# A change to a kernel

A Trainium2 kernel in raw Bass. Each change is traced through the code before it is run; then its result is given, and at the end why.

## The inputs

The reference program's inputs, by name, type and shape:

~~~text
x: float32 [4, 512, 512]
ctx_2048: float32 [4, 64, 512]
mask_BxS2_ik0: int32 [4, 64]
g_xattn: float32 [1]
g_ffn: float32 [1]
L0_xattn_Wq: float32 [512, 512]
L0_xattn_bq: float32 [512]
L0_xattn_Wk: float32 [512, 512]
L0_xattn_bk: float32 [512]
L0_xattn_Wv: float32 [512, 512]
L0_xattn_bv: float32 [512]
L0_xattn_Wo: float32 [512, 512]
L0_xattn_bo: float32 [512]
L0_xattn_ln_gamma: float32 [512]
L0_xattn_ln_beta: float32 [512]
L0_xattn_residual_scale: float32 []
L0_ffn_gate_weight: float32 [8, 512]
L0_ffn_gate_up_proj: float32 [8, 2048, 512]
L0_ffn_down_proj: float32 [8, 512, 1024]
~~~

## The kernel

This version passes the check below. Parts that the changes do not touch are left out, as marked.

~~~python
import concourse.bass as bass
from concourse import mybir
from contextlib import ExitStack
ALU = mybir.AluOpType
ACT = mybir.ActivationFunctionType
AX = mybir.AxisListType
F32 = mybir.dt.float32
F32R = mybir.dt.float32r
I32 = mybir.dt.int32
F16 = mybir.dt.float16
P = 128
H = 512
KC = H // P
NB = 4
S = 512
TT = S // P
NT = NB * TT
TOK = NB * S
T = 64
CT = (NB + 1) * T
NH, HD = 16, 32
PAIRS = NH // 2
E = 8
I = 1024
TOPK = 2
GU = 4
DH = 2
PW = 4 * 512
IC = I // P
MAXT = TOK * TOPK // P + E - 1
V_ORDER = (3, 0, 1, 2)
SLOTT = MAXT + 3
EPS = 1e-5
INV_SCALE = float(HD) ** -0.5
CLIP = 50.0 / INV_SCALE
NEG_BIG = -3.0e38
HW = H + E
LO_ROW = 32
RING = 4
def flamingo_gated_block(nc, x, ctx_t, mask, w_attn, b_cols, b_rows, gates, gate_t, w_exp, out):
    st = ExitStack()
    with st:
        def sb(name, shape, dt=F32, scope=st):
            return scope.enter_context(nc.sbuf_tensor(name, shape, dt))
        def sem(name):
            return st.enter_context(nc.semaphore(name))
        bank = [st.enter_context(nc.psum_tensor(f"bank{i}", [P, 512], F32)) for i in range(8)]
        h_dram = nc.dram_tensor("h_rows", [TOK + P, HW], F32).ap()
# ... lines 49 to 73 left out
        pa = ExitStack()
        o_un = sb("o_un", [P, KC, S], F32, pa)
        sc = sb("sc", [P, 2, S], F32, pa)
        ex = sb("ex", [P, 2, S], F32, pa)
        o_hi = sb("o_hi", [P, KC, S], F32R, pa)
        o_lo = sb("o_lo", [P, KC, S], F32R, pa)
        dh = sb("dh", [P, TT, H], F32, pa)
        xr = sb("xr", [P, TT, H], F32, pa)
        w_hi = sb("w_hi", [P, 2, KC, H], F32R, pa)
        w_lo = sb("w_lo", [P, 2, KC, H], F32R, pa)
        kvw = ExitStack()
        wk_hi, wk_lo, wv_hi, wv_lo = (sb(n, [P, KC, H], F32R, kvw) for n in ("wk_hi", "wk_lo", "wv_hi", "wv_lo"))
        kvw.close()
        xt_hi = sb("xt_hi", [P, KC, S], F32R, pa)
        xt_lo = sb("xt_lo", [P, KC, S], F32R, pa)
        q_hi = sb("q_hi", [P, KC, S], F32R, pa)
        q_lo = sb("q_lo", [P, KC, S], F32R, pa)
        cts = ExitStack()
        c_hi = sb("c_hi", [P, KC, CT], F32R, cts)
        c_lo = sb("c_lo", [P, KC, CT], F32R, cts)
        cts.close()
        ex_hi = sb("ex_hi", [P, RING, S], F32R, pa)
        ex_lo = sb("ex_lo", [P, RING, S], F32R, pa)
        ht = sb("ht", [P, 2, KC, P], F32, pa)
        k_all = sb("k_all", [P, KC, NB * T], F32, pa)
        crs = ExitStack()
        c_raw = sb("c_raw", [P, KC, CT], F32, crs)
        crs.close()
        v_all = sb("v_all", [P, NB + 1, H], F32, pa)
# ... lines 103 to 108 left out
        bo_two = sb("bo_two", [P, H], F32R, pa)
# ... lines 110 to 116 left out
        rows = sb("rows", [P, 4, H], F32, pa)
# ... lines 118 to 138 left out
        raw = sb("raw", [P, GU + DH, PW], F32, pe_)
# ... lines 140 to 187 left out
        def f32(ap):
            return ap.bitcast(F32)
        wload = [sem(f"attn_weights{w}_loaded") for w in range(4)]
        cload, xload, rload, crload, setup = (sem(n) for n in
            ("constants_loaded", "x_loaded", "residual_loaded", "context_loaded", "pool_setup"))
# ... lines 193 to 197 left out
        c_h, c_l, kv_mm, kv_sb, k_h, k_l, v_h, v_l = (sem(n) for n in
            ("context_hi", "context_lo", "kv_product", "kv_biased", "k_hi_placed", "k_lo_placed",
             "v_hi_placed", "v_lo_placed"))
# ... lines 201 to 211 left out
        bo_done = sem("delta_bias_split")
# ... lines 213 to 226 left out
        block = st.enter_context(nc.Block())
        def product3(eng, psum, a_hi, a_lo, b_hi, b_lo, n=KC, first=True, last=True):
            for k in range(n):
                for j, (a, b) in enumerate(((a_hi, b_hi), (a_hi, b_lo), (a_lo, b_hi))):
                    mm = eng.matmul(psum, a(k), b(k), start=(first and k == 0 and j == 0),
                                    stop=(last and k == n - 1 and j == 2))
            return mm
        weight_halves = ((wk_hi[:, :, :], wk_lo[:, :, :]), (wv_hi[:, :, :], wv_lo[:, :, :]),
                         (w_hi[:, 0, :, :], w_lo[:, 0, :, :]), (w_hi[:, 1, :, :], w_lo[:, 1, :, :]))
        def h_bank(t, tail):
            return bank[t % 2 + (4 if tail and t >= 2 else 0)]
        def v_heads(n, q, g):
            v = v_all[g * T:g * T + T, bass.ds(n + 1 - g, 1), :].rearrange("p o (m a d) -> p (o m) a d", m=KC, a=4)
            return v[:, :, 2 * q + g, :]
        def plain(eng):
            eng.wait_ge(wload[0], 16)
        @block.sync
        def _(sp):
            sp.sem_inc(x1_store, 16 * TT)
            sp.sem_inc(h_store, 16 * TT)
            sp.dma_start(c_raw[:, :, :], ctx_t).then_inc(crload, 16)
            for w in range(2):
                sp.dma_start(raw[:, w, :], w_attn[w]).then_inc(wload[w], 16)
            sp.dma_start(xs[:, :, :], x_b[0]).then_inc(xload, 16)
            for w in range(2, 4):
                sp.dma_start(raw[:, w, :], w_attn[w]).then_inc(wload[w], 16)
            def stores(n):
                for t in range(TT):
                    sp.wait_ge(x1_done, n * TT + t + 1)
                    sp.dma_start(out_rows[n * TT + t], xr[:, t, :]).then_inc(x1_store, 16)
                    sp.wait_ge(h_done, n * TT + t + 1)
                    sp.dma_start(h_rows[n * TT + t], dh[:, t, :]).then_inc(h_store, 16)
            def batch(b, back, front):
                if front:
                    sp.wait_ge(hs_done, b * TT + TT)
                    sp.dma_start(xs[:, :, :], x_b[b + 1]).then_inc(xload, 16)
                if back:
                    stores(b - 1)
                sp.wait_ge(x1_store, (b + 1) * 16 * TT)
                sp.dma_start(xr[:, :, :], x_b[b]).then_inc(rload, 16)
            batch(0, False, True)
            with sp.Fori(1, NB - 1) as b:
                batch(b, True, True)
            batch(NB - 1, True, False)
            sp.wait_ge(o_l, NT)
            sp.wait_ge(e_l, NB * PAIRS)
            for p in range(2):
                sp.dma_start(raw[:, p, :], w_exp[0, p]).then_inc(raw_in[p], 16)
            sp.wait_ge(d_mm, NT)
            for p in range(2, GU):
                sp.dma_start(raw[:, p, :], w_exp[0, p]).then_inc(raw_in[p], 16)
            stores(NB - 1)
            sp.wait_ge(x1_store, 16 * (NT + TT))
            sp.wait_ge(h_store, 16 * (NT + TT))
            sp.wait_ge(lg_done, TT + NT)
            for p in range(GU, GU + DH):
                sp.dma_start(raw[:, p, :], w_exp[0, p]).then_inc(raw_in[p], 16)
            sp.wait_ge(cw_ready, 1)
            sp.dma_start(h_cw, cw[:, :, :]).then_inc(cw_store, 16)
            sp.wait_ge(gath, 16)
            with sp.Fori(1, E) as e:
                for p in range(GU):
                    sp.wait_ge(gu_split, (e - 1) * GU + p + 1)
                    sp.dma_start(raw[:, p, :], w_exp[e, p]).then_inc(raw_in[p], 16)
                for p in range(DH):
                    sp.wait_ge(dn_split, (e - 1) * DH + p + 1)
                    sp.dma_start(raw[:, GU + p, :], w_exp[e, GU + p]).then_inc(raw_in[GU + p], 16)
        @block.vector
        def _(dve):
# ... lines 296 to 298 left out
            dve.wait_ge(c_h, 1)
            dve.tensor_tensor(c_lo[:, :, :], c_raw[:, :, :], f32(c_hi[:, :, :]), ALU.subtract).then_inc(c_l, 1)
            def split_weight(w):
                hi, lo = (a.rearrange("p k n -> p (k n)") for a in weight_halves[w])
                dve.wait_ge(w_hi_done, w + 1)
                if w == 3:
                    dve.scalar_tensor_tensor(out=lo, in0=raw[:, w, :], scalar=tg[:, 2:3], in1=f32(hi),
                                             op0=ALU.mult, op1=ALU.subtract).then_inc(w_lo_done, 1)
                else:
                    dve.tensor_tensor(lo, raw[:, w, :], f32(hi), ALU.subtract).then_inc(w_lo_done, 1)
            def ln_statistics(n, tiles=range(TT)):
                for t in tiles:
                    if t == 0:
                        dve.wait_ge(xload, (n + 1) * 16)
                    bn = dve.bn_stats(st_a[:, t, :], xs[:, t, :])
                if TT - 1 not in tiles:
                    return
                bn.then_inc(ln_stats, 1)
                plain(dve)
                dve.wait_ge(ln_stats, n + 1)
                for t in range(TT):
                    bn = dve.bn_aggr(mv_a[:, t, :], st_a[:, t, :])
                bn.then_inc(ln_mean, 1)
                dve.wait_ge(ln_mean, n + 1)
                dve.tensor_scalar(mn_a[:, :], mv_a[:, :, 0], -1.0, None, ALU.mult)
                dve.tensor_scalar(ve_a[:, :], mv_a[:, :, 1], EPS, None, ALU.add).then_inc(ln_var, 1)
            def x_low(n, k):
                dve.wait_ge(xt_h, n * KC + k + 1)
                dve.tensor_tensor(xt_lo[:, k, :], bank[k % 2][:, :], f32(xt_hi[:, k, :]),
                                  ALU.subtract).then_inc(xt_l, 1)
            def q_low(n, m):
                dve.wait_ge(q_h, n * KC + m + 1)
                dve.scalar_tensor_tensor(out=q_lo[:, m, :], in0=bank[2 + m % 2][:, :], scalar=bcol[:, 0, m:m + 1],
                                         in1=f32(q_hi[:, m, :]), op0=ALU.add, op1=ALU.subtract).then_inc(q_l, 1)
            def k_low(n):
                for g in range(4):
                    r = slice(g * HD, g * HD + HD)
                    c = slice((g % 2) * T, (g % 2) * T + T)
                    dve.wait_ge(k_h, n * 4 + g + 1)
                    dve.tensor_tensor(kbd_lo[r, :, c], k_all[r, :, bass.ds(n * T, T)], f32(kbd_hi[r, :, c]),
                                      ALU.subtract).then_inc(k_l, 1)
            def v_low(n):
                for i in range(4):
                    q, g = i // 2, i % 2
                    r = slice(g * T, g * T + T)
                    dve.wait_ge(v_h, n * 4 + i + 1)
                    dve.tensor_tensor(vbd_lo[r, :, q, 2 * q + g, :], v_heads(n, q, g),
                                      f32(vbd_hi[r, :, q, 2 * q + g, :]), ALU.subtract).then_inc(v_l, 1)
            def invert_sums(n):
                dve.wait_ge(den_c, n + 1)
                dve.reciprocal(rden[:, :], den[:, :]).then_inc(den_r, 1)
                dve.wait_ge(den_r, n + 1)
                dve.tensor_scalar(r_two[0:LO_ROW + NH, :], rden[:, :], 1.0, None, ALU.mult).then_inc(r_h, 1)
                dve.wait_ge(r_h, n + 1)
                dve.tensor_tensor(r_two[2 * LO_ROW:3 * LO_ROW + NH, :], rden[:, :], f32(r_two[0:LO_ROW + NH, :]),
                                  ALU.subtract).then_inc(r_l, 1)
            def normalise(n, m):
                dve.wait_ge(r_mm, n * KC + m + 1)
                dve.wait_ge(o_ev, n * KC + m + 1)
                dve.tensor_tensor(o_un[:, m, :], bank[m % 2][:, :], o_un[:, m, :], ALU.mult).then_inc(o_nd, 1)
            def update_and_residual(n, u, r):
                if r is not None:
# ... lines 361 to 363 left out
                    dve.scalar_tensor_tensor(out=xr[:, r, :], in0=dh[:, r, :], scalar=rs[:, r:r + 1],
                                             in1=xr[:, r, :], op0=ALU.mult, op1=ALU.add).then_inc(x1_done, 1)
                    dve.wait_ge(x1_done, n * TT + r + 1)
                    dve.bn_stats(st6h[:, r, :], xr[:, r, :]).then_inc(hstats, 1)
# ... lines 368 to 374 left out
                if r is not None:
                    dve.wait_ge(hmean, n * TT + r + 1)
                    dve.tensor_scalar(veh[:, r:r + 1], mvh[:, r, 1:2], EPS, None, ALU.add).then_inc(hvar, 1)
                if u is not None:
                    plain(dve)
                    dve.wait_ge(dstats, n * TT + u + 1)
                    dve.bn_aggr(mv[:, u, :], st6[:, u, :]).then_inc(dmean, 1)
                    dve.wait_ge(dmean, n * TT + u + 1)
                    dve.tensor_scalar(ve[:, u:u + 1], mv[:, u, 1:2], EPS, None, ALU.add).then_inc(dvar, 1)
                    dve.wait_ge(h_store, (n + 1) * 16 * TT)
                    dve.scalar_tensor_tensor(out=dh[:, u, :], in0=bank[2 + u % 2][:, :], scalar=mv[:, u, 0:1],
                                             in1=rows[:, 2, :], op0=ALU.subtract, op1=ALU.mult).then_inc(dgam, 1)
            def keep_logits(n, t):
                dve.wait_ge(lg_mm, n * TT + t + 1)
                dve.tensor_copy(logits[:, bass.ds(n * TT + t, 1), :].rearrange("p a e -> p (a e)"),
                                h_bank(t, True)[:, 0:E]).then_inc(lg_done, 1)
            def clip(b, s, first=False):
                dve.wait_ge(s_mm, b * PAIRS + s + 1)
                if not first:
                    dve.wait_ge(s_exp, b * PAIRS + s - 1)
                dve.tensor_scalar(sc[:, s % 2, :], bank[4 + s % 2][:, :], lim[:, bass.ds(b, 1)], -CLIP,
                                  ALU.min, ALU.max).then_inc(s_clip, 1)
            def batch(b, back, front):
                if back:
                    for m in range(KC):
                        normalise(b - 1, m)
                clip(b, 2)
                clip(b, 3)
                if front:
                    ln_statistics(b + 1)
                if back:
                    update_and_residual(b - 1, 0, None)
                clip(b, 4)
                clip(b, 5)
                if back:
                    update_and_residual(b - 1, 1, 0)
                    update_and_residual(b - 1, 2, 1)
                if front and back:
                    x_low(b + 1, 0)
                    x_low(b + 1, 1)
                clip(b, 6)
                clip(b, 7)
                if front:
                    if not back:
                        x_low(b + 1, 0)
                        x_low(b + 1, 1)
                    x_low(b + 1, 2)
                    x_low(b + 1, 3)
                if back:
                    update_and_residual(b - 1, 3, 2)
                    update_and_residual(b - 1, None, 3)
                if front:
                    k_low(b + 1)
                    q_low(b + 1, 0)
                invert_sums(b)
                if front:
                    q_low(b + 1, 1)
                    clip(b + 1, 0)
                    clip(b + 1, 1)
                    v_low(b + 1)
                    q_low(b + 1, 2)
                    q_low(b + 1, 3)
                if not back:
                    split_weight(3)
            split_weight(0)
            split_weight(1)
            ln_statistics(0)
            dve.wait_ge(cload, 80)
            dve.tensor_scalar(tg[:, 2:3], gsc[:, 2:3], 0.0, 0.3, ALU.max, ALU.min).then_inc(dset, 1)
            dve.tensor_scalar(lim[:, :], mask_sb[:, :], 0.5, 2.0 * CLIP, ALU.is_gt, ALU.mult).then_inc(dset, 1)
            dve.wait_ge(dset, 2)
            dve.wait_ge(gates_ready, 1)
            dve.tensor_scalar(lim[:, :], lim[:, :], -CLIP, None, ALU.add).then_inc(dset, 1)
            dve.tensor_scalar(rows[:, 1, :], rows[:, 1, :], tg[:, 2:3], None, ALU.mult).then_inc(dset, 1)
            dve.tensor_scalar(rows[:, 2:4, :], rows[:, 2:4, :], tg[:, 0:1], None, ALU.mult).then_inc(dset, 1)
            dve.wait_ge(dset, 5)
            dve.wait_ge(setup, 22)
            dve.tensor_scalar(bo_two[0:1, :], rows[0:1, 1, :], 1.0, None, ALU.mult).then_inc(bo_done, 1)
            dve.tensor_scalar(bo_two[LO_ROW:LO_ROW + 1, :], rows[LO_ROW:LO_ROW + 1, 1, :], 1.0, None,
                              ALU.mult).then_inc(bo_done, 1)
            dve.wait_ge(bo_done, 2)
            dve.tensor_tensor(bo_two[LO_ROW:LO_ROW + 1, :], rows[LO_ROW:LO_ROW + 1, 1, :],
                              f32(bo_two[LO_ROW:LO_ROW + 1, :]), ALU.subtract).then_inc(bo_done, 1)
            dve.wait_ge(kv_mm, 1)
            for h in range(2):
                dve.tensor_tensor(k_all[:, 2 * h:2 * h + 2, :], bank[6 + h][:, :].rearrange("p (k t) -> p k t", k=2),
                                  bcol[:, 1, 2 * h:2 * h + 2].unsqueeze(2).to_broadcast([P, 2, NB * T]),
                                  ALU.add).then_inc(kv_sb, 1)
            def v_bias(i, places):
                dve.wait_ge(kv_mm, i + 2)
                for place in places:
                    dve.tensor_tensor(v_all[:, place, :], bank[2 + (place - 1) % NB][:, :], rows[:, 0, :],
                                      ALU.add).then_inc(kv_sb, 1)
            v_bias(0, (NB, 0))
            x_low(0, 0)
            x_low(0, 1)
            split_weight(2)
            v_bias(1, (1,))
            x_low(0, 2)
            x_low(0, 3)
            v_bias(2, (2,))
            k_low(0)
            v_low(0)
            v_bias(3, (3,))
            q_low(0, 0)
            q_low(0, 1)
            clip(0, 0, True)
            clip(0, 1, True)
            q_low(0, 2)
            q_low(0, 3)
            batch(0, False, True)
            with dve.Fori(1, NB - 1) as b:
                batch(b, True, True)
            batch(NB - 1, True, False)
            normalise(NB - 1, 0)
            for m in range(KC):
                if m < KC - 1:
                    normalise(NB - 1, m + 1)
                dve.wait_ge(o_h, (NB - 1) * KC + m + 1)
                dve.tensor_tensor(o_lo[:, m, :], o_un[:, m, :], f32(o_hi[:, m, :]), ALU.subtract).then_inc(o_l, 1)
            for t in range(TT + 1):
                update_and_residual(NB - 1, t if t < TT else None, t - 1 if t > 0 else None)
            for t in range(TT):
                keep_logits(NB - 1, t)
            def split_lo(dst, hi, p, done):
                dve.tensor_tensor(dst.rearrange("p k n -> p (k n)"), raw[:, p, :],
                                  f32(hi.rearrange("p k n -> p (k n)")), ALU.subtract).then_inc(done, 1)
            def first_gu(p):
                dve.wait_ge(gu_hi, p + 1)
                split_lo(g_lo[:, p, :, :], g_hi[:, p, :, :], p, gu_split)
            step = [0]
            def link(ins):
                step[0] += 1
                ins.then_inc(rt, 1)
                dve.wait_ge(rt, step[0])
            def bc(ap):
                return ap.to_broadcast(NE3)
            dve.wait_ge(rt_pool, 12)
            dve.wait_ge(lg_done, TT + NT)
            def bc(ap):
                return ap.to_broadcast(NE3)
            def choose(c, lg, m):
                link(dve.tensor_reduce(m[:, :, 0], lg, AX.X, ALU.max))
                link(dve.tensor_tensor(eq[:, :, :], lg, bc(m[:, :, :]), ALU.is_equal))
                link(dve.scalar_tensor_tensor(out=tmp3[:, :, :], in0=eq[:, :, :], scalar=-float(E),
                                              in1=iota_e[:, :, :], op0=ALU.mult, op1=ALU.add))
                link(dve.tensor_reduce(i1[:, :, 0], tmp3[:, :, :], AX.X, ALU.min))
                link(dve.tensor_tensor(oh[:, c, :, :], iota_e2[:, :, :], bc(i1[:, :, :]), ALU.is_equal))
# ... lines 523 to 582 left out
            dve.tensor_tensor(gt_lo[:, :, :].rearrange("p k n -> p (k n)"), bank[6][:, :],
                              f32(gt_hi[:, :, :].rearrange("p k n -> p (k n)")), ALU.subtract).then_inc(gt_l, 1)
            first_gu(1)
            first_gu(2)
            first_gu(3)
            used = dve.value_load(n_tiles[0:1, 0:1], min_val=1, max_val=MAXT)
            with dve.Fori(0, used) as g:
# ... lines 590 to 592 left out
                def hidden_lo(p):
                    dve.wait_ge(hd_h, g * GU + p + 1)
                    dve.tensor_tensor(hd_lo[:, 2 * p:2 * p + 2, :].rearrange("p k n -> p (k n)"),
                                      bank[4 + p % 2][:, 0:256],
                                      f32(hd_hi[:, 2 * p:2 * p + 2, :].rearrange("p k n -> p (k n)")),
                                      ALU.subtract).then_inc(hd_l, 1)
                def next_lo(p):
                    dve.wait_ge(gu_hi, expert * GU + GU + p + 1)
                    split_lo(g_lo[:, p, :, :], g_hi[:, p, :, :], p, gu_split)
                def down_lo(p):
                    dve.wait_ge(dn_h, expert * DH + p + 1)
                    split_lo(dn_lo[:, p, :, :], dn_hi[:, p, :, :], GU + p, dn_split)
                with dve.If(first):
                    down_lo(0)
                for p in range(GU):
                    dve.wait_ge(silu_done, g * GU + p + 1)
                    dve.tensor_tensor(hid[:, p, :], silu[:, p, :], bank[p][:, 256:512], ALU.mult).then_inc(hid_done, 1)
                    if p >= 2:
                        hidden_lo(p - 2)
# ... lines 612 to 620 left out
                dve.tensor_tensor(gt_lo[:, :, :].rearrange("p k n -> p (k n)"), bank[6][:, :],
                                  f32(gt_hi[:, :, :].rearrange("p k n -> p (k n)")), ALU.subtract).then_inc(gt_l, 1)
                with dve.If(last):
                    next_lo(2)
                    next_lo(3)
        @block.gpsimd
        def _(pool):
            pool.memset(ident[:, :], 0.0).then_inc(setup, 1)
            pool.wait_ge(setup, 1)
            pool.affine_select(out=ident[:, :], in_=ident[:, :], compare_op=ALU.not_equal, fill=1.0,
                               base=0, pattern=[[-1, P]], channel_multiplier=1).then_inc(setup, 1)
            pool.memset(mhalf[:, :], -0.5).then_inc(setup, 1)
            for tile in (kbd_hi, kbd_lo, vbd_hi, vbd_lo, hsel, two_rows, bo_two, bsel, r_two):
                pool.memset(f32(tile[:]), 0.0).then_inc(setup, 1)
            pool.memset(ones_s[:, :, :, :], 1.0).then_inc(setup, 1)
            pool.memset(den[:, :], 1.0).then_inc(setup, 1)
            pool.wait_ge(setup, 14)
            for g in range(2):
                pool.memset(f32(hsel[g * T:g * T + T, NH - 2 + g:NH - 1 + g]), 1.0).then_inc(setup, 1)
# ... lines 640 to 651 left out
            def ln_inverse(n):
                pool.wait_ge(ln_var, n + 1)
                pool.tensor_tensor(rs_a[:, :], ve_a[:, :], mhalf[:, :], ALU.pow).then_inc(ln_rstd, 1)
                pool.wait_ge(ln_rstd, n + 1)
                pool.tensor_tensor(nm_a[:, :], mn_a[:, :], rs_a[:, :], ALU.mult).then_inc(ln_bias, 1)
            def o_low(n, m):
                pool.wait_ge(o_h, n * KC + m + 1)
                pool.tensor_tensor(o_lo[:, m, :], o_un[:, m, :], f32(o_hi[:, m, :]), ALU.subtract).then_inc(o_l, 1)
            def add_beta(n, t):
                pool.wait_ge(rload, (n + 1) * 16)
                pool.tensor_tensor(xr[:, t, :], xr[:, t, :], rows[:, 3, :], ALU.add).then_inc(xb_done, 1)
            def inverse_delta(n, t):
                pool.wait_ge(dvar, n * TT + t + 1)
                pool.tensor_tensor(rs[:, t:t + 1], ve[:, t:t + 1], mhalf[:, 0:1], ALU.pow).then_inc(drstd, 1)
            def inverse_h(n, t):
                pool.wait_ge(hvar, n * TT + t + 1)
                pool.tensor_tensor(rsh[:, t:t + 1], veh[:, t:t + 1], mhalf[:, 0:1], ALU.pow).then_inc(hrstd, 1)
                plain(pool)
                pool.wait_ge(hrstd, n * TT + t + 1)
                pool.tensor_scalar(nmh[:, t:t + 1], mvh[:, t, 0:1], rsh[:, t:t + 1], -1.0,
                                   ALU.mult, ALU.mult).then_inc(hbias, 1)
            def ex_low(b, s):
                pool.wait_ge(e_h, b * PAIRS + s + 1)
                pool.tensor_tensor(ex_lo[:, s % RING, :], ex[:, s % 2, :], f32(ex_hi[:, s % RING, :]),
                                   ALU.subtract).then_inc(e_l, 1)
            def batch(b, back, front):
                if back:
                    o_low(b - 1, 0)
                    o_low(b - 1, 1)
                    add_beta(b - 1, 0)
                    o_low(b - 1, 2)
                    o_low(b - 1, 3)
                    add_beta(b - 1, 1)
                ex_low(b, 2)
                ex_low(b, 3)
                if front:
                    ln_inverse(b + 1)
                if back:
                    inverse_delta(b - 1, 0)
                    add_beta(b - 1, 2)
                ex_low(b, 4)
                ex_low(b, 5)
                if back:
                    inverse_delta(b - 1, 1)
                    inverse_h(b - 1, 0)
                    add_beta(b - 1, 3)
                    inverse_delta(b - 1, 2)
                    inverse_h(b - 1, 1)
                ex_low(b, 6)
                ex_low(b, 7)
                if back:
                    inverse_delta(b - 1, 3)
                    inverse_h(b - 1, 2)
                    inverse_h(b - 1, 3)
                if front:
                    ex_low(b + 1, 0)
                    ex_low(b + 1, 1)
            pool.wait_ge(setup, 22)
            ln_inverse(0)
            def pattern(ap, pat, base_, cm):
                pool.iota(ap, pattern=pat, base=base_, channel_multiplier=cm,
                          allow_small_or_imprecise_dtypes=True).then_inc(rt_pool, 1)
# ... lines 714 to 755 left out
            def gather(rows):
                pool.indirect_dma_start(out=xg[:, 0:HW], out_offset=None, in_=h_dram[:, :],
                                        in_offset=bass.IndirectOffsetOnAxis(ap=rows, axis=0)
                                        ).then_inc(gath, 16)
# ... lines 760 to 792 left out
        def _(act):
# ... lines 794 to 797 left out
            act.dma_start(gate_w[:, :, :], gate_t).then_inc(cload, 16)
            act.dma_start(rows[:, :, :], b_rows.partition_broadcast(P)).then_inc(cload, 16)
            act.wait_ge(crload, 16)
            act.activation(c_hi[:, :, :], c_raw[:, :, :], ACT.Copy).then_inc(c_h, 1)
            def split_weight(w):
                act.wait_ge(wload[w], 16)
                hi = weight_halves[w][0].rearrange("p k n -> p (k n)")
                if w == 3:
                    act.wait_ge(dset, 1)
                    act.activation(hi, raw[:, w, :], ACT.Copy, scale=tg[:, 2:3]).then_inc(w_hi_done, 1)
                else:
                    act.activation(hi, raw[:, w, :], ACT.Copy).then_inc(w_hi_done, 1)
            def normalise_x(n, tiles=range(TT)):
                act.wait_ge(ln_bias, n + 1)
                for t in tiles:
                    act.activation(hs[:, t, :], xs[:, t, :], ACT.Identity, scale=rs_a[:, t:t + 1],
                                   bias=nm_a[:, t:t + 1]).then_inc(hs_done, 1)
            def x_high(n, chunks=range(KC)):
                for k in chunks:
                    act.wait_ge(xt_tr, n * KC + k + 1)
                    act.activation(xt_hi[:, k, :], bank[k % 2][:, :], ACT.Copy).then_inc(xt_h, 1)
            def q_high(n, m):
                act.wait_ge(q_mm, n * KC + m + 1)
                act.activation(q_hi[:, m, :], bank[2 + m % 2][:, :], ACT.Identity,
                               bias=bcol[:, 0, m:m + 1]).then_inc(q_h, 1)
            def k_high(n):
                for g in range(4):
                    r = slice(g * HD, g * HD + HD)
                    act.activation(kbd_hi[r, :, (g % 2) * T:(g % 2) * T + T], k_all[r, :, bass.ds(n * T, T)],
                                   ACT.Copy).then_inc(k_h, 1)
            def v_high(n):
                for i in range(4):
                    q, g = i // 2, i % 2
                    act.activation(vbd_hi[g * T:g * T + T, :, q, 2 * q + g, :], v_heads(n, q, g),
                                   ACT.Copy).then_inc(v_h, 1)
            def o_high(n, m):
                act.wait_ge(o_nd, n * KC + m + 1)
                act.activation(o_hi[:, m, :], o_un[:, m, :], ACT.Copy).then_inc(o_h, 1)
            def normalise_h(n, t):
                act.wait_ge(x1_done, n * TT + t + 1)
                act.wait_ge(hbias, n * TT + t + 1)
                act.activation(dh[:, t, :], xr[:, t, :], ACT.Identity, scale=rsh[:, t:t + 1],
                               bias=nmh[:, t:t + 1]).then_inc(h_done, 1)
            def h_copy(n, t, tail=False):
                act.wait_ge(h_tr, n * TT + t + 1)
                if tail and t >= 2:
                    act.wait_ge(lg_mm, n * TT + t - 1)
                act.activation(ht[:, t % 2, :, :].rearrange("p k n -> p (k n)"), h_bank(t, tail)[:, :],
                               ACT.Copy).then_inc(h_ev, 1)
            def keep_logits(n, t):
                act.wait_ge(lg_mm, n * TT + t + 1)
                act.activation(logits[:, bass.ds(n * TT + t, 1), :].rearrange("p a e -> p (a e)"),
                               h_bank(t, False)[:, 0:E], ACT.Copy).then_inc(lg_done, 1)
            def exp_and_high(b, s, first=False):
                act.wait_ge(s_clip, b * PAIRS + s + 1)
                if not first:
                    act.wait_ge(e_l, b * PAIRS + s - 1)
                act.activation(ex[:, s % 2, :], sc[:, s % 2, :], ACT.Exp, scale=INV_SCALE).then_inc(s_exp, 1)
                act.wait_ge(s_exp, b * PAIRS + s + 1)
                if not first:
                    act.wait_ge(pair_mm, b * PAIRS + s - RING + 1)
                act.activation(ex_hi[:, s % RING, :], ex[:, s % 2, :], ACT.Copy).then_inc(e_h, 1)
            def batch(b, back, front):
                def exps(s):
                    act.wait_ge(s_clip, b * PAIRS + s + 1)
                    act.wait_ge(e_l, b * PAIRS + s - 1)
                    act.activation(ex[:, s % 2, :], sc[:, s % 2, :], ACT.Exp, scale=INV_SCALE).then_inc(s_exp, 1)
                    act.wait_ge(s_exp, b * PAIRS + s + 1)
                    if s >= RING or back:
                        act.wait_ge(pair_mm, b * PAIRS + s - RING + 1)
                    act.activation(ex_hi[:, s % RING, :], ex[:, s % 2, :], ACT.Copy).then_inc(e_h, 1)
                def o_copy(m):
                    act.wait_ge(pair_mm, b * PAIRS + 2 * m + 2)
                    if back:
                        act.wait_ge(o_l, (b - 1) * KC + m + 1)
                    act.activation(o_un[:, m, :], bank[6][:, :], ACT.Copy).then_inc(o_ev, 1)
# ... lines 874 to 938 left out
                    split_weight(3)
            split_weight(0)
            split_weight(1)
            act.wait_ge(cload, 80)
            act.activation(tg[:, 0:2], gsc[:, 0:2], ACT.Tanh).then_inc(gates_ready, 1)
            normalise_x(0)
            x_high(0, range(0, 2))
            split_weight(2)
            x_high(0, range(2, KC))
            act.wait_ge(setup, 22)
            act.wait_ge(pad_store, 48)
            act.wait_ge(kv_sb, 5)
            k_high(0)
            v_high(0)
            q_high(0, 0)
            q_high(0, 1)
            exp_and_high(0, 0, True)
            exp_and_high(0, 1, True)
            q_high(0, 2)
# ... lines 958 to 964 left out
            def split_hi(dst, p, done):
                act.activation(dst.rearrange("p k n -> p (k n)"), raw[:, p, :], ACT.Copy).then_inc(done, 1)
            def first_gu(p):
                act.wait_ge(raw_in[p], 16)
                split_hi(g_hi[:, p, :, :], p, gu_hi)
# ... lines 970 to 996 left out
                def hidden_hi(p):
                    act.wait_ge(hd_tr, g * GU + p + 1)
                    act.activation(hd_hi[:, 2 * p:2 * p + 2, :].rearrange("p k n -> p (k n)"),
                                   bank[4 + p % 2][:, 0:256], ACT.Copy).then_inc(hd_h, 1)
                def next_hi(p):
                    act.wait_ge(raw_in[p], expert * 16 + 32)
                    split_hi(g_hi[:, p, :, :], p, gu_hi)
                def down_hi(p):
                    act.wait_ge(raw_in[GU + p], expert * 16 + 16)
                    split_hi(dn_hi[:, p, :, :], GU + p, dn_h)
# ... lines 1007 to 1035 left out
        def _(pe):
            pe.sem_inc(y_ready, 1)
            pe.wait_ge(setup, 22)
            def stay_busy(n, psum):
                for _ in range(n):
                    pe.transpose(psum[:, 0:P], ident[:, :], ident[:, :])
            def x_transposes(n, chunks=range(KC)):
                pe.wait_ge(hs_done, n * TT + TT)
                for k in chunks:
                    if k >= 2:
                        pe.wait_ge(xt_l, n * KC + k - 1)
                    for t in range(TT):
                        tr = pe.transpose(bank[k % 2][:, t * P:(t + 1) * P], hs[:, t, k * P:(k + 1) * P], ident[:, :])
                    tr.then_inc(xt_tr, 1)
            def q_product(n, m):
                if m == 0:
                    pe.wait_ge(xt_l, n * KC + KC)
                product3(pe, bank[2 + m % 2][:, :],
                         lambda k: w_hi[:, 0, k, m * P:(m + 1) * P], lambda k: w_lo[:, 0, k, m * P:(m + 1) * P],
                         lambda k: xt_hi[:, k, :], lambda k: xt_lo[:, k, :]).then_inc(q_mm, 1)
            def scores(b, m):
                pe.wait_ge(q_l, b * KC + m + 1)
                if m == 0:
                    pe.wait_ge(k_l, b * 4 + 4)
                else:
                    pe.wait_ge(s_clip, b * PAIRS + 2 * m)
                for j, (k_, q_) in enumerate(((kbd_hi, q_hi), (kbd_hi, q_lo), (kbd_lo, q_hi))):
                    for half in range(2):
                        r = slice(half * 64, half * 64 + 64)
                        mm = pe.matmul(bank[4 + half][:, :], k_[r, m, :], q_[r, m, :], start=(j == 0), stop=(j == 2))
                        if j == 2:
                            mm.then_inc(s_mm, 1)
            def pv(b, s, back):
                m, j = s // 2, s % 2
                pe.wait_ge(e_l, b * PAIRS + s + 1)
                if s == 0:
                    pe.wait_ge(v_l, b * 4 + 4)
                if j == 0 and (m >= 1 or back):
                    pe.wait_ge(o_ev, b * KC + m)
                if s == 0 and back:
                    pe.wait_ge(den_c, b)
                product3(pe, bank[6][:, :],
                         lambda k: vbd_hi[:, m, j, :, :].rearrange("p a d -> p (a d)"),
                         lambda k: vbd_lo[:, m, j, :, :].rearrange("p a d -> p (a d)"),
# ... lines 1080 to 1085 left out
            def spread(n, m):
                if m == 0:
                    pe.wait_ge(r_l, n + 1)
                    pe.wait_ge(lg_done, n * TT + TT)
                if m >= 2:
                    pe.wait_ge(o_nd, n * KC + m - 1)
                for half in range(2):
                    cols = slice(half * (S // 2), (half + 1) * (S // 2))
                    mm = pe.matmul(bank[m % 2][:, cols], bsel[:, half, m, :, :].rearrange("p a d -> p (a d)"), r_two[:, :],
                                   start=True, stop=True)
                mm.then_inc(r_mm, 1)
            def o_product(n, t):
                if t >= 2:
                    pe.wait_ge(dgam, n * TT + t - 1)
                for k in range(KC):
                    if t == 0:
                        pe.wait_ge(o_l, n * KC + k + 1)
                    mm = product3(pe, bank[2 + t % 2][:, :],
                                  lambda _: o_hi[:, k, t * P:(t + 1) * P], lambda _: o_lo[:, k, t * P:(t + 1) * P],
                                  lambda _: w_hi[:, 1, k, :], lambda _: w_lo[:, 1, k, :],
                                  n=1, first=(k == 0), last=False)
                pe.matmul(bank[2 + t % 2][:, :], two_rows[:, :], bo_two[:, :], start=False, stop=True).then_inc(d_mm, 1)
            def h_transposes(n, t, tail=False):
                pe.wait_ge(h_done, n * TT + t + 1)
                if t >= 2 and not tail:
                    pe.wait_ge(lg_done, n * TT + TT + t - 1)
                for k in range(KC):
                    tr = pe.transpose(h_bank(t, tail)[:, k * P:(k + 1) * P], dh[:, t, k * P:(k + 1) * P], ident[:, :])
                tr.then_inc(h_tr, 1)
            def router(n, t, tail=False):
                pe.wait_ge(h_ev, n * TT + t + 1)
                for k in range(KC):
                    mm = pe.matmul(h_bank(t, tail)[:, 0:E], ht[:, t % 2, k, :], gate_w[:, k, :],
                                   start=(k == 0), stop=(k == KC - 1))
                mm.then_inc(lg_mm, 1)
            def first_part(b):
                scores(b, 0)
                pe.wait_ge(q_l, b * KC + 1)
                q_product(b, 2)
                pe.wait_ge(q_l, b * KC + 2)
                q_product(b, 3)
            def batch(b, back, front):
                if back:
                    spread(b - 1, 0)
# ... lines 1130 to 1198 left out
            for m in range(KC):
                mm = product3(pe, bank[6 + m // 2][:, (m % 2) * NB * T:(m % 2 + 1) * NB * T],
                              lambda k: wk_hi[:, k, m * P:(m + 1) * P], lambda k: wk_lo[:, k, m * P:(m + 1) * P],
                              lambda k: c_hi[:, k, 0:NB * T], lambda k: c_lo[:, k, 0:NB * T])
            mm.then_inc(kv_mm, 1)
            pe.wait_ge(w_lo_done, 2)
            for i, n in enumerate(V_ORDER):
                two = slice(n * T, n * T + 2 * T)
                product3(pe, bank[2 + n][:, :], lambda k: c_hi[:, k, two], lambda k: c_lo[:, k, two],
                         lambda k: wv_hi[:, k, :], lambda k: wv_lo[:, k, :]).then_inc(kv_mm, 1)
                if i < 2:
                    x_transposes(0, range(2 * i, 2 * i + 2))
            pe.wait_ge(w_lo_done, 3)
            pe.wait_ge(kv_sb, 5)
            q_product(0, 0)
            pe.wait_ge(kv_sb, 6)
            q_product(0, 1)
            pe.wait_ge(kv_sb, 2 + NB + 1)
            pe.wait_ge(bo_done, 3)
            first_part(0)
            batch(0, False, True)
            with pe.Fori(1, NB - 1) as b:
                batch(b, True, True)
            batch(NB - 1, True, False)
            for m in range(KC):
# ... lines 1224 to 1252 left out
            def slot_rows(n):
                pe.wait_ge(gath, n * 16 + 16)
                for k in range(KC):
                    tr = pe.transpose(bank[6][:, k * P:(k + 1) * P], xg[:, k * P:(k + 1) * P], ident[:, :])
                tr.then_inc(gt_tr, 1)
# ... lines 1258 to 1260 left out
            with pe.Fori(0, used) as g:
                expert = pe.value_load(tile_tab[0:1, bass.ds(g, 1), 0:1].rearrange("p a b -> p (a b)"), min_val=0, max_val=E - 1)
                def hidden_t(p):
                    pe.wait_ge(hid_done, g * GU + p + 1)
                    pe.wait_ge(hd_l, g * GU + p + 1)
                    for c in range(2):
                        tr = pe.transpose(bank[4 + p % 2][:, c * P:(c + 1) * P], hid[:, p, c * P:(c + 1) * P], ident[:, :])
                    tr.then_inc(hd_tr, 1)
                def down(c):
                    if c % 2 == 0:
                        pe.wait_ge(hd_l, g * GU + c // 2 + 3)
                    if c % 4 == 0:
                        pe.wait_ge(dn_split, expert * DH + c // 4 + 1)
                    if c == 0:
                        pe.wait_ge(y_ready, g + 1)
                    mm = product3(pe, bank[7][:, :], lambda k: hd_hi[:, c, :], lambda k: hd_lo[:, c, :],
                                  lambda k: dn_hi[:, c // 4, c % 4, :], lambda k: dn_lo[:, c // 4, c % 4, :],
                                  n=1, first=(c == 0), last=(c == IC - 1))
                    if c == IC - 1:
                        mm.then_inc(y_mm, 1)
                pe.wait_ge(gt_l, g + 1)
                for p in range(GU):
                    pe.wait_ge(gu_split, expert * GU + p + 1)
                    product3(pe, bank[p][:, :], lambda k: gt_hi[:, k, :], lambda k: gt_lo[:, k, :],
                             lambda k: g_hi[:, p, k, :], lambda k: g_lo[:, p, k, :]).then_inc(gu_mm, 1)
                    if p >= 2:
                        hidden_t(p - 2)
# ... lines 1288 to 1297 left out
def kernel(x, ctx_2048, mask_BxS2_ik0, g_xattn, g_ffn, L0_xattn_Wq, L0_xattn_bq, L0_xattn_Wk, L0_xattn_bk,
# ... lines 1299 to 1303 left out
    def c(a):
        return np.ascontiguousarray(np.asarray(a))
    def by_rows(w):
        return np.asarray(w).T.reshape(-1, P, w.shape[0]).transpose(1, 0, 2)
    mask = np.tile(np.asarray(mask_BxS2_ik0).T, (2, 1))
    ctx_t = np.asarray(ctx_2048)[[0, 1, 2, 3, 0]].transpose(2, 0, 1).reshape(KC, P, CT).transpose(1, 0, 2)
    w_attn = np.stack([by_rows(w).reshape(P, KC * H) for w in (L0_xattn_Wk, L0_xattn_Wv, L0_xattn_Wq, L0_xattn_Wo)])
# ... lines 1311 to 1321 left out
    for name, a in ins.items():
        arrays[f"in_{name}"] = c(a)
        aps[name] = nc.dram_tensor(f"in_{name}", a.shape, mybir.dt.from_np(a.dtype), kind="ExternalInput").ap()
    out = nc.dram_tensor("out_rows", [TOK + P, H], F32, kind="ExternalOutput").ap()
# ... lines 1326 to 1329 left out
~~~

## The check

Each version is built for the chip and then run in the instruction-level simulator with its race detector on. The run must end, and the outputs must be finite and agree with the reference within bounds. A version can fail by a data race, a semaphore race, a deadlock, NaN or inf, wrong values, a read of memory that it has not written, or a refusal by the build. The simulator fills memory that was never written with NaN and refuses most reads of bytes that still belong to an earlier tile.

## Change 1, to the kernel above

~~~diff
--- before.py
+++ after.py
@@ -29,6 +29,7 @@
 IC = I // P
 MAXT = TOK * TOPK // P + E - 1
 V_ORDER = (3, 0, 1, 2)
+V_BANK = (2, 3, 7, 5)
 SLOTT = MAXT + 3
 EPS = 1e-5
 INV_SCALE = float(HD) ** -0.5
@@ -77,21 +78,24 @@
         ex = sb("ex", [P, 2, S], F32, pa)
         o_hi = sb("o_hi", [P, KC, S], F32R, pa)
         o_lo = sb("o_lo", [P, KC, S], F32R, pa)
+        vw = ExitStack()
+        wv_hi, wv_lo = (sb(n, [P, KC, H], F32R, vw) for n in ("wv_hi", "wv_lo"))
+        vw.close()
         dh = sb("dh", [P, TT, H], F32, pa)
         xr = sb("xr", [P, TT, H], F32, pa)
-        w_hi = sb("w_hi", [P, 2, KC, H], F32R, pa)
-        w_lo = sb("w_lo", [P, 2, KC, H], F32R, pa)
+        wq_hi, wq_lo = (sb(n, [P, KC, H], F32R, pa) for n in ("wq_hi", "wq_lo"))
+        cts = ExitStack()
+        c_hi = sb("c_hi", [P, KC, CT], F32R, cts)
+        c_lo = sb("c_lo", [P, KC, CT], F32R, cts)
+        cts.close()
+        wo_hi, wo_lo = (sb(n, [P, KC, H], F32R, pa) for n in ("wo_hi", "wo_lo"))
         kvw = ExitStack()
-        wk_hi, wk_lo, wv_hi, wv_lo = (sb(n, [P, KC, H], F32R, kvw) for n in ("wk_hi", "wk_lo", "wv_hi", "wv_lo"))
+        wk_hi, wk_lo = (sb(n, [P, KC, H], F32R, kvw) for n in ("wk_hi", "wk_lo"))
         kvw.close()
         xt_hi = sb("xt_hi", [P, KC, S], F32R, pa)
         xt_lo = sb("xt_lo", [P, KC, S], F32R, pa)
         q_hi = sb("q_hi", [P, KC, S], F32R, pa)
         q_lo = sb("q_lo", [P, KC, S], F32R, pa)
-        cts = ExitStack()
-        c_hi = sb("c_hi", [P, KC, CT], F32R, cts)
-        c_lo = sb("c_lo", [P, KC, CT], F32R, cts)
-        cts.close()
         ex_hi = sb("ex_hi", [P, RING, S], F32R, pa)
         ex_lo = sb("ex_lo", [P, RING, S], F32R, pa)
         ht = sb("ht", [P, 2, KC, P], F32, pa)
@@ -232,7 +236,7 @@
                                     stop=(last and k == n - 1 and j == 2))
             return mm
         weight_halves = ((wk_hi[:, :, :], wk_lo[:, :, :]), (wv_hi[:, :, :], wv_lo[:, :, :]),
-                         (w_hi[:, 0, :, :], w_lo[:, 0, :, :]), (w_hi[:, 1, :, :], w_lo[:, 1, :, :]))
+                         (wq_hi[:, :, :], wq_lo[:, :, :]), (wo_hi[:, :, :], wo_lo[:, :, :]))
         def h_bank(t, tail):
             return bank[t % 2 + (4 if tail and t >= 2 else 0)]
         def v_heads(n, q, g):
@@ -245,10 +249,9 @@
             sp.sem_inc(x1_store, 16 * TT)
             sp.sem_inc(h_store, 16 * TT)
             sp.dma_start(c_raw[:, :, :], ctx_t).then_inc(crload, 16)
-            for w in range(2):
-                sp.dma_start(raw[:, w, :], w_attn[w]).then_inc(wload[w], 16)
+            sp.dma_start(raw[:, 0, :], w_attn[0]).then_inc(wload[0], 16)
             sp.dma_start(xs[:, :, :], x_b[0]).then_inc(xload, 16)
-            for w in range(2, 4):
+            for w in range(1, 4):
                 sp.dma_start(raw[:, w, :], w_attn[w]).then_inc(wload[w], 16)
             def stores(n):
                 for t in range(TT):
@@ -263,6 +266,8 @@
                 if back:
                     stores(b - 1)
                 sp.wait_ge(x1_store, (b + 1) * 16 * TT)
+                if not back:
+                    sp.wait_ge(kv_mm, 5)
                 sp.dma_start(xr[:, :, :], x_b[b]).then_inc(rload, 16)
             batch(0, False, True)
             with sp.Fori(1, NB - 1) as b:
@@ -437,24 +442,17 @@
                 if not back:
                     split_weight(3)
             split_weight(0)
-            split_weight(1)
             ln_statistics(0)
             dve.wait_ge(cload, 80)
             dve.tensor_scalar(tg[:, 2:3], gsc[:, 2:3], 0.0, 0.3, ALU.max, ALU.min).then_inc(dset, 1)
             dve.tensor_scalar(lim[:, :], mask_sb[:, :], 0.5, 2.0 * CLIP, ALU.is_gt, ALU.mult).then_inc(dset, 1)
+            split_weight(1)
             dve.wait_ge(dset, 2)
             dve.wait_ge(gates_ready, 1)
             dve.tensor_scalar(lim[:, :], lim[:, :], -CLIP, None, ALU.add).then_inc(dset, 1)
             dve.tensor_scalar(rows[:, 1, :], rows[:, 1, :], tg[:, 2:3], None, ALU.mult).then_inc(dset, 1)
             dve.tensor_scalar(rows[:, 2:4, :], rows[:, 2:4, :], tg[:, 0:1], None, ALU.mult).then_inc(dset, 1)
             dve.wait_ge(dset, 5)
-            dve.wait_ge(setup, 22)
-            dve.tensor_scalar(bo_two[0:1, :], rows[0:1, 1, :], 1.0, None, ALU.mult).then_inc(bo_done, 1)
-            dve.tensor_scalar(bo_two[LO_ROW:LO_ROW + 1, :], rows[LO_ROW:LO_ROW + 1, 1, :], 1.0, None,
-                              ALU.mult).then_inc(bo_done, 1)
-            dve.wait_ge(bo_done, 2)
-            dve.tensor_tensor(bo_two[LO_ROW:LO_ROW + 1, :], rows[LO_ROW:LO_ROW + 1, 1, :],
-                              f32(bo_two[LO_ROW:LO_ROW + 1, :]), ALU.subtract).then_inc(bo_done, 1)
             dve.wait_ge(kv_mm, 1)
             for h in range(2):
                 dve.tensor_tensor(k_all[:, 2 * h:2 * h + 2, :], bank[6 + h][:, :].rearrange("p (k t) -> p k t", k=2),
@@ -463,25 +461,32 @@
             def v_bias(i, places):
                 dve.wait_ge(kv_mm, i + 2)
                 for place in places:
-                    dve.tensor_tensor(v_all[:, place, :], bank[2 + (place - 1) % NB][:, :], rows[:, 0, :],
+                    dve.tensor_tensor(v_all[:, place, :], bank[V_BANK[(place - 1) % NB]][:, :], rows[:, 0, :],
                                       ALU.add).then_inc(kv_sb, 1)
             v_bias(0, (NB, 0))
             x_low(0, 0)
             x_low(0, 1)
             split_weight(2)
-            v_bias(1, (1,))
             x_low(0, 2)
             x_low(0, 3)
-            v_bias(2, (2,))
+            v_bias(1, (1,))
             k_low(0)
             v_low(0)
-            v_bias(3, (3,))
+            v_bias(2, (2,))
             q_low(0, 0)
             q_low(0, 1)
             clip(0, 0, True)
             clip(0, 1, True)
+            v_bias(3, (3,))
             q_low(0, 2)
             q_low(0, 3)
+            dve.wait_ge(setup, 22)
+            dve.tensor_scalar(bo_two[0:1, :], rows[0:1, 1, :], 1.0, None, ALU.mult).then_inc(bo_done, 1)
+            dve.tensor_scalar(bo_two[LO_ROW:LO_ROW + 1, :], rows[LO_ROW:LO_ROW + 1, 1, :], 1.0, None,
+                              ALU.mult).then_inc(bo_done, 1)
+            dve.wait_ge(bo_done, 2)
+            dve.tensor_tensor(bo_two[LO_ROW:LO_ROW + 1, :], rows[LO_ROW:LO_ROW + 1, 1, :],
+                              f32(bo_two[LO_ROW:LO_ROW + 1, :]), ALU.subtract).then_inc(bo_done, 1)
             batch(0, False, True)
             with dve.Fori(1, NB - 1) as b:
                 batch(b, True, True)
@@ -942,13 +947,13 @@
             act.wait_ge(cload, 80)
             act.activation(tg[:, 0:2], gsc[:, 0:2], ACT.Tanh).then_inc(gates_ready, 1)
             normalise_x(0)
-            x_high(0, range(0, 2))
             split_weight(2)
-            x_high(0, range(2, KC))
+            x_high(0)
             act.wait_ge(setup, 22)
             act.wait_ge(pad_store, 48)
+            act.wait_ge(kv_sb, 2)
+            k_high(0)
             act.wait_ge(kv_sb, 5)
-            k_high(0)
             v_high(0)
             q_high(0, 0)
             q_high(0, 1)
@@ -1051,8 +1056,15 @@
                 if m == 0:
                     pe.wait_ge(xt_l, n * KC + KC)
                 product3(pe, bank[2 + m % 2][:, :],
-                         lambda k: w_hi[:, 0, k, m * P:(m + 1) * P], lambda k: w_lo[:, 0, k, m * P:(m + 1) * P],
+                         lambda k: wq_hi[:, k, m * P:(m + 1) * P], lambda k: wq_lo[:, k, m * P:(m + 1) * P],
                          lambda k: xt_hi[:, k, :], lambda k: xt_lo[:, k, :]).then_inc(q_mm, 1)
+            def v_product(i):
+                n = V_ORDER[i]
+                two = slice(n * T, n * T + 2 * T)
+                if i == 3:
+                    pe.wait_ge(kv_sb, 2)
+                product3(pe, bank[V_BANK[n]][:, :], lambda k: c_hi[:, k, two], lambda k: c_lo[:, k, two],
+                         lambda k: wv_hi[:, k, :], lambda k: wv_lo[:, k, :]).then_inc(kv_mm, 1)
             def scores(b, m):
                 pe.wait_ge(q_l, b * KC + m + 1)
                 if m == 0:
@@ -1070,6 +1082,9 @@
                 pe.wait_ge(e_l, b * PAIRS + s + 1)
                 if s == 0:
                     pe.wait_ge(v_l, b * 4 + 4)
+                    if not back:
+                        pe.wait_ge(kv_sb, 2 + NB + 1)
+                        pe.wait_ge(bo_done, 3)
                 if j == 0 and (m >= 1 or back):
                     pe.wait_ge(o_ev, b * KC + m)
                 if s == 0 and back:
@@ -1102,7 +1117,7 @@
                         pe.wait_ge(o_l, n * KC + k + 1)
                     mm = product3(pe, bank[2 + t % 2][:, :],
                                   lambda _: o_hi[:, k, t * P:(t + 1) * P], lambda _: o_lo[:, k, t * P:(t + 1) * P],
-                                  lambda _: w_hi[:, 1, k, :], lambda _: w_lo[:, 1, k, :],
+                                  lambda _: wo_hi[:, k, :], lambda _: wo_lo[:, k, :],
                                   n=1, first=(k == 0), last=False)
                 pe.matmul(bank[2 + t % 2][:, :], two_rows[:, :], bo_two[:, :], start=False, stop=True).then_inc(d_mm, 1)
             def h_transposes(n, t, tail=False):
@@ -1120,6 +1135,7 @@
                 mm.then_inc(lg_mm, 1)
             def first_part(b):
                 scores(b, 0)
+                v_product(3)
                 pe.wait_ge(q_l, b * KC + 1)
                 q_product(b, 2)
                 pe.wait_ge(q_l, b * KC + 2)
@@ -1202,19 +1218,16 @@
                               lambda k: c_hi[:, k, 0:NB * T], lambda k: c_lo[:, k, 0:NB * T])
             mm.then_inc(kv_mm, 1)
             pe.wait_ge(w_lo_done, 2)
-            for i, n in enumerate(V_ORDER):
-                two = slice(n * T, n * T + 2 * T)
-                product3(pe, bank[2 + n][:, :], lambda k: c_hi[:, k, two], lambda k: c_lo[:, k, two],
-                         lambda k: wv_hi[:, k, :], lambda k: wv_lo[:, k, :]).then_inc(kv_mm, 1)
-                if i < 2:
-                    x_transposes(0, range(2 * i, 2 * i + 2))
+            v_product(0)
+            x_transposes(0, range(0, 2))
+            v_product(1)
+            x_transposes(0, range(2, KC))
+            v_product(2)
             pe.wait_ge(w_lo_done, 3)
             pe.wait_ge(kv_sb, 5)
             q_product(0, 0)
             pe.wait_ge(kv_sb, 6)
             q_product(0, 1)
-            pe.wait_ge(kv_sb, 2 + NB + 1)
-            pe.wait_ge(bo_done, 3)
             first_part(0)
             batch(0, False, True)
             with pe.Fori(1, NB - 1) as b:
~~~

### Trace

1. The hunks in order.
- Constants: adds `V_BANK = (2, 3, 7, 5)`.
- Tiles: `wv_*` now lie under `dh`/`xr`; `wk_*` stay under `xt_*`; `w_hi`/`w_lo` become `wq_*`, `wo_*`; `c_*` move from under `ex_*` to under `wo_*`.
- `weight_halves`: new names.
- sync: `xs` load moves ahead of weight 1; `xr` load of batch 0 gains `kv_mm >= 5`.
- vector: `split_weight(1)` later, `v_bias` spread out and reading `V_BANK`, `bo_two` writes and the `setup` wait moved after `q_low(0, 3)`.
- scalar: `x_high(0)` whole; `k_high(0)` after `kv_sb >= 2`, `v_high(0)` after 5.
- tensor: `v_product`, two waits moved into `pv`, `v_product(3)` into `first_part`, new weight names.

2. Space and addresses. A `[P, KC, H]` fp32 tile is 8 KiB per partition. `wv_hi`, `wv_lo` cover exactly `dh`, `xr`. Four tiles `wq_hi, wq_lo, wo_hi, wo_lo` take the 32 KiB that `w_hi`, `w_lo` took, so later offsets stay. `c_hi` and `c_lo` are 4*320*4 = 5120 B each; 10240 B fit under the 16 KiB of `wo_*`. `c_hi` and bytes 0 to 3071 of `c_lo` lie under `wo_hi`, the rest of `c_lo` under `wo_lo`. No growth.

3. Can the load of `xr` overwrite `wv_lo` while PE reads it? The new line `sp.wait_ge(kv_mm, 5)` answers. `kv_mm` gets 1 from K and one per `v_product`, so 5 means all four. The Trainium skill's TensorE page states that matmuls start and complete in program order, so the last product's increment covers all earlier reads. The DVE write of `wv_lo` precedes through `w_lo_done >= 2`.

4. `dh` over `wv_hi`. DVE's first write of `dh` is in `update_and_residual(0, 0)`, in batch 1. DVE has passed `v_bias(3)`, whose wait is `kv_mm >= 5`. DVE's own read of `wv_hi` in `split_weight(1)` is complete by then, since PE needed `w_lo_done >= 2` before the products.

5. Can ACT's `split_weight(3)` overwrite `c_hi` while `v_product(3)` reads it? It stands at the end of ACT's batch 0. `exps(4)` waits `pair_mm >= 1`; `pv(0, 0)` follows `first_part(0)` on PE. The exact lines that call `exps` are left out, yet DVE's `clip(0, 6)` and Pool's `ex_low(0, 6)` need those exponentials in the same batch. DVE writes `wo_lo` after `w_hi_done >= 4` and its own `kv_mm >= 5`. This overlay is ordered on what is printed.

6. `xt_hi` over `wk_hi`: `x_high(0)` needs `xt_tr`, and the transposes follow the K product on PE. `q_*` and `ex_*` lose their overlays. The readers `q_product` and `o_product` use the new names, filled by `weight_halves[2]` and `[3]`.

7. Banks. `V_ORDER` gives n = 3, 0, 1, 2, hence banks 5, 2, 3, 7. `v_bias(0, (4, 0))` reads (4-1)%4 = 3 and (0-1)%4 = 3, bank 5; places 1, 2, 3 read banks 2, 3, 7. All agree. Bank 7 still holds K results until DVE's second add, and `pe.wait_ge(kv_sb, 2)` precedes product 3. `q_product(0, 0)` into bank 2 waits `kv_sb >= 5`, which is 2 + 2 + 1, after `v_bias(1)`. `q_product(0, 1)` into bank 3 waits 6, after `v_bias(2)`. `scores(0, 0)` writes banks 4 and 5; its `k_l >= 4` comes from DVE after `v_bias(0)`, so bank 5 is free. DVE reading banks 4 and 5 in `clip` meets PE in bank 7, a different bank.

8. Removed waits on PE: `kv_sb >= 7` and `bo_done >= 3` reappear in `pv` for s == 0 and not back. Does the hidden tail of `pv` use bank 7? If so it comes after the `v_bias(3)` read, because 7 is its count. `bo_two` is first read in `o_product`, later still.

9. DVE's `setup >= 22` now follows `k_low(0)` and `v_low(0)`, which write `kbd_lo` and `vbd_lo` that Pool zeroes. Is the zeroing still ordered? `k_low` waits `k_h >= 1`, and ACT raises it only after `act.wait_ge(setup, 22)`. `v_low` waits `v_h` likewise. The moved `bo_two` writes stand behind their own wait.

10. `v_all` reads. `v_heads(0, ...)` takes places 1 and 0, done at `kv_sb` 5, the count ACT waits. Batch 1 needs place 2: PE's `kv_sb >= 7` before `pv(0, 0)` and ACT's `pair_mm` wait carry that over. `k_high(0)` reads only `k_all`, complete at 2.

11. Deadlock walk at start. ACT: splits 0, 1, tanh, `normalise_x(0)`, split 2, four `x_high`. DVE: split 0, statistics, split 1, K adds, `v_bias(0)`, `x_low` 0 and 1, split 2 (ACT did `w_hi_done` 3 before `x_high`), `x_low` 2 and 3, `v_bias(1)`. PE: `v_product(0)`, chunks 0 and 1, `v_product(1)`, chunks 2 and 3 on `xt_l` 1 and 2, `v_product(2)`. Each wait finds its source earlier. Then `k_low`, `v_low`, `v_bias(2)` on `kv_mm` 4; q 0 and 1; scores; two clips; `v_bias(3)` on `kv_mm` 5, issued right after scores. PE's next waits, `q_l` 1 and 2, are already met by DVE before the clips. SP's wait for 5 blocks only loads and stores needed later. No cycle.

12. `first_part(b)` now calls `v_product(3)` with no condition on `b`. Is it called again for later batches? The one printed call is `first_part(0)`; most of PE's `batch` is left out. A repeat would rewrite bank 7 from overwritten `c_*` bytes. This cannot be settled from the printed lines. The neighbouring `pv` edit guards its one-time waits with `not back`, while this one has no guard.

13. Expert tiles of `pe_` may lie over the `wo_*` region, whose inner order changed. Their allocation is left out; the `d_mm >= NT` wait on raw 2 and 3 is printed, and nothing shown conflicts.

14. Forecast: no printed line yields a race, cycle or stale read. The riskiest new access is the bank 7 and `c_*` use of `v_product(3)`, closed for batch 0 by `pe.wait_ge(kv_sb, 2)` and by the `kv_sb` wait in `pv`. The remaining doubt is a repeated `first_part` in the hidden batch, which would appear as a data race or wrong values. A pass is expected.

Verdict before the run: it passes the check (chance of passing: 69 in 100).

### Result

The version passed the check.

## Why change 1 passed

A near version failed with a data race:

~~~text
RaceCondition: Single-core race (core 0)
WRITE(ex_hi) without proper synchronization with prior op READ(c_hi) which is PE instruction #132, but this WRITE is only synchronized with PE instructions through #129.
Prior Instruction I-2473 :  PE Matmult out=[dt.float32@bank7_set:[[512, 128], [1, 512]]] in=[dt.float32r@wv_lo_set:[[2048, 128], [1, 512]], dt.float32r@c_hi_set+128:[[1280, 128], [1, 128]]] start_tensor_calc=False stop_tensor_calc=False tile_size=(128, 128) tile_position=(0, 0) 
[cut]
~~~

From that version to this one (the hunks that bear on the fault; 3 others are left out):

~~~diff
--- before.py
+++ after.py
@@ -84,6 +84,10 @@
         dh = sb("dh", [P, TT, H], F32, pa)
         xr = sb("xr", [P, TT, H], F32, pa)
-        w_hi = sb("w_hi", [P, 2, KC, H], F32R, pa)
-        w_lo = sb("w_lo", [P, 2, KC, H], F32R, pa)
+        wq_hi, wq_lo = (sb(n, [P, KC, H], F32R, pa) for n in ("wq_hi", "wq_lo"))
+        cts = ExitStack()
+        c_hi = sb("c_hi", [P, KC, CT], F32R, cts)
+        c_lo = sb("c_lo", [P, KC, CT], F32R, cts)
+        cts.close()
+        wo_hi, wo_lo = (sb(n, [P, KC, H], F32R, pa) for n in ("wo_hi", "wo_lo"))
         kvw = ExitStack()
         wk_hi, wk_lo = (sb(n, [P, KC, H], F32R, kvw) for n in ("wk_hi", "wk_lo"))
@@ -93,8 +97,4 @@
         q_hi = sb("q_hi", [P, KC, S], F32R, pa)
         q_lo = sb("q_lo", [P, KC, S], F32R, pa)
-        cts = ExitStack()
-        c_hi = sb("c_hi", [P, KC, CT], F32R, cts)
-        c_lo = sb("c_lo", [P, KC, CT], F32R, cts)
-        cts.close()
         ex_hi = sb("ex_hi", [P, RING, S], F32R, pa)
         ex_lo = sb("ex_lo", [P, RING, S], F32R, pa)
~~~

The place most likely to break is `c_hi` under `v_product(3)`, which now runs after `scores(0, 0)`.

In the near version `c_hi` still lay under `ex_hi`. The message names PE Matmult I-2473, reading `c_hi_set+128` and writing `bank7`. That is `v_product(3)`: n = 2, `two` starts at 128, `V_BANK[2]` = 7. The unsynchronised `WRITE(ex_hi)` is likely `exp_and_high(0, 0, True)`. Its latest link to PE is `s_clip`, which `clip` raises after the scores' `s_mm` (the `q_mm` waits before it point to earlier matmuls); hence "only synchronized with PE instructions through #129". In the original kernel every read of `c_*` came before `q_product(0, 0)` on PE, so that chain covered it.

Here `cts` opens and closes before `wo_hi, wo_lo`, so the first later writers of those bytes are the two `split_weight(3)`. On ACT the printed `q_high(0, 2)` waits `q_mm >= 3`, and `q_product(0, 2)` follows `v_product(3)` in `first_part`. On DVE `v_bias(3, (3,))` waits `kv_mm >= 5`.

The deciding rule combines the code's overlay order with the Trainium skill's TensorE statement that matmuls complete in program order: a reuse is safe only if the writer waits, directly or through another engine, on a PE increment issued at or after the last read.

On a chip. No chip run of this version is shown, and a pass in the simulator leaves that open.

The trace in hindsight. The forecast was right, and step 5 decided it: it names the right overlay. On ACT it goes through `exps(4)`, whose call site is left out; the printed `q_high(0, 2)` with `q_mm >= 3` closes it sooner.

Step 14 is false in "closed for batch 0 by `pe.wait_ge(kv_sb, 2)` and by the `kv_sb` wait in `pv`" as far as `c_*` goes: those waits protect bank 7 and `v_all`. The `c_*` bytes are kept by `q_mm >= 3` on ACT and `kv_mm >= 5` on DVE.

Steps 8, 12 and 13 rest on left-out lines. The pass shows that no repeated `v_product(3)` and no expert overlay broke the check.

To carry over. When a matmul is moved later in a queue, recheck every tile laid over its operands: the first writer of those bytes must wait, directly or through another engine, on an increment from that matmul, a later one or a drain behind it, not from the work it used to precede.
